# Score operand rows of the attention and row-max phases placed four partitions apart, with the query tiles moved to a longer-lived allocation

A Trainium2 kernel in raw Bass, reviewed for correctness before it was run.

## The reference

~~~python
import numpy as np
import jax
import jax.numpy as jnp
def _softmax(x, axis=-1):
    return jax.nn.softmax(x, axis=axis)
def _gelu(x):
    return jax.nn.gelu(x, approximate=True)
def _silu(x):
    return jax.nn.silu(x)
def _sigmoid(x):
    return jax.nn.sigmoid(x)
def _layernorm(x, axis=-1, eps=1e-5):
    m = jnp.mean(x, axis=axis, keepdims=True)
    v = jnp.var(x, axis=axis, keepdims=True)
    return (x - m) / jnp.sqrt(v + eps)
def _scatter_add(tgt, idx, src, axis=0):
    return tgt.at[idx].add(src)
def _segment_sum(src, seg, n):
    return jax.ops.segment_sum(src, seg, n)
kernel_name = 'mk_adj_resnorm_d4_adj_128_ca932c'
def setup_inputs(seed: int = 0):
    np.random.seed(seed)
    _w = jnp.asarray
    def _rec_inputs():
        import jax
        import jax.numpy as jnp
        _gk = jax.random.key(seed)
        x = -0.000929 + 1 * jax.random.normal(jax.random.fold_in(_gk, 1), (3327, 128), jnp.float32)
        _a = jax.random.bernoulli(jax.random.fold_in(_gk, 2), 0.00120228, (3327, 3327))
        _a = jnp.logical_or(_a, jnp.swapaxes(_a, -1, -2))
        _a = jnp.logical_or(_a, jnp.eye(3327, dtype=bool))
        _af = _a.astype(jnp.float32)
        _af = _af * jax.random.uniform(jax.random.fold_in(_gk, 3), (3327, 3327), jnp.float32, 0.05, 1)
        adj = _af
        return x, adj
    x, adj = _rec_inputs()
    def _L0_gnn_setup():
        import jax, jax.numpy as jnp
        import numpy as np
        N = 8192
        IN_F = 128
        OUT_F = 128
        key = jax.random.key(seed)
        k1, k2, k3, k4 = jax.random.split(key, 4)
        x = jax.random.normal(k1, (N, IN_F), dtype=jnp.float32)
        adj = jax.random.uniform(k2, (N, N), dtype=jnp.float32)
        lim = 1.0 / np.sqrt(IN_F)
        W = jax.random.uniform(k3, (OUT_F, IN_F), dtype=jnp.float32, minval=-lim, maxval=lim)
        b = jax.random.uniform(k4, (OUT_F,), dtype=jnp.float32, minval=-lim, maxval=lim)
        return {'x': x, 'adj': adj, 'W': W, 'b': b}
    _L0_gnn_all = _L0_gnn_setup()
    _L0_gnn_in = {k: v for k, v in _L0_gnn_all.items() if k in ('W', 'b', )}
    del _L0_gnn_all
    def _L1_gnn_setup():
        import jax, jax.numpy as jnp
        import numpy as np
        N = 1024
        D = 128
        H = 8
        key = jax.random.key(seed)
        ks = jax.random.split(key, 7)
        s = (D * H) ** (-0.5)
        return {'x': jax.random.normal(ks[0], (N, D), dtype=jnp.float32), 'spatial_encoding': jax.random.normal(ks[1], (N, N), dtype=jnp.float32), 'edge_encoding': jax.random.normal(ks[2], (N, N), dtype=jnp.float32), 'Wq': jax.random.normal(ks[3], (D * H, D), dtype=jnp.float32) * s, 'Wk': jax.random.normal(ks[4], (D * H, D), dtype=jnp.float32) * s, 'Wv': jax.random.normal(ks[5], (D * H, D), dtype=jnp.float32) * s, 'Wo': jax.random.normal(ks[6], (D, D * H), dtype=jnp.float32) * s}
    _L1_gnn_all = _L1_gnn_setup()
    _L1_gnn_in = {k: v for k, v in _L1_gnn_all.items() if k in ('Wq', 'Wk', 'Wv', 'Wo', )}
    del _L1_gnn_all
    def _L2_gnn_setup():
        import jax, jax.numpy as jnp
        import numpy as np
        N = 8192
        F = 128
        U = 128
        EDGE_P = 0.002
        def adj_norm(adj):
            a_hat = adj + jnp.eye(adj.shape[0], dtype=adj.dtype)
            d_inv_sqrt = jax.lax.rsqrt(jnp.sum(a_hat, axis=-1))
            return a_hat * d_inv_sqrt[:, None] * d_inv_sqrt[None, :]
        key = jax.random.key(seed)
        k1, k2, k3 = jax.random.split(key, 3)
        a = (jax.random.uniform(k1, (N, N)) < EDGE_P).astype(jnp.float32)
        adj = jnp.maximum(a, a.T)
        x = jax.random.normal(k2, (N, F), dtype=jnp.float32)
        W = jax.random.normal(k3, (F, U), dtype=jnp.float32) * 0.05
        b = jnp.zeros((U,), dtype=jnp.float32)
        return {'x': x, 'adj': adj, 'W': W, 'b': b}
    _L2_gnn_all = _L2_gnn_setup()
    _L2_gnn_in = {k: v for k, v in _L2_gnn_all.items() if k in ('W', 'b', )}
    del _L2_gnn_all
    def _L3_gnn_setup():
        import jax, jax.numpy as jnp
        import numpy as np
        N = 8192
        IN_DIM = 128
        OUT_DIM = 128
        DENSITY = 0.01
        key = jax.random.key(seed)
        kx, ka, kw, ks, kd = jax.random.split(key, 5)
        x = jax.random.normal(kx, (N, IN_DIM), dtype=jnp.float32) * 0.1
        adj_matrix = (jax.random.uniform(ka, (N, N)) < DENSITY).astype(jnp.float32)
        adj_matrix = jnp.maximum(adj_matrix, jnp.eye(N, dtype=jnp.float32))
        weight = jax.random.normal(kw, (OUT_DIM, IN_DIM), dtype=jnp.float32) * 0.05
        att_src = jax.random.normal(ks, (1, OUT_DIM), dtype=jnp.float32) * 0.1
        att_dst = jax.random.normal(kd, (1, OUT_DIM), dtype=jnp.float32) * 0.1
        return {'x': x, 'adj_matrix': adj_matrix, 'weight': weight, 'att_src': att_src, 'att_dst': att_dst}
    _L3_gnn_all = _L3_gnn_setup()
    _L3_gnn_in = {k: v for k, v in _L3_gnn_all.items() if k in ('weight', 'att_src', 'att_dst', )}
    del _L3_gnn_all
    return {
        "x": x,
        "adj": adj,
        "L0_gnn_W": _L0_gnn_in["W"],
        "L0_gnn_b": _L0_gnn_in["b"],
        "L1_gnn_Wq": _L1_gnn_in["Wq"],
        "L1_gnn_Wk": _L1_gnn_in["Wk"],
        "L1_gnn_Wv": _L1_gnn_in["Wv"],
        "L1_gnn_Wo": _L1_gnn_in["Wo"],
        "L2_gnn_W": _L2_gnn_in["W"],
        "L2_gnn_b": _L2_gnn_in["b"],
        "L3_gnn_weight": _L3_gnn_in["weight"],
        "L3_gnn_att_src": _L3_gnn_in["att_src"],
        "L3_gnn_att_dst": _L3_gnn_in["att_dst"],
    }
def reference(x, adj, L0_gnn_W, L0_gnn_b, L1_gnn_Wq, L1_gnn_Wk, L1_gnn_Wv, L1_gnn_Wo, L2_gnn_W, L2_gnn_b, L3_gnn_weight, L3_gnn_att_src, L3_gnn_att_dst):
    import jax
    import jax.numpy as jnp
    def _L0_gnn_ref(x, adj, W, b):
        import jax, jax.numpy as jnp
        import numpy as np
        N = 8192
        IN_F = 128
        OUT_F = 128
        h = x @ W.T + b
        a = adj + jnp.eye(adj.shape[0], dtype=adj.dtype)
        rowsum = a.sum(axis=1)
        r_inv_sqrt = jnp.where(rowsum > 0, rowsum ** (-0.5), 0.0)
        a_norm = a * r_inv_sqrt[:, None] * r_inv_sqrt[None, :]
        return a_norm @ h
    def _L1_gnn_ref(x, spatial_encoding, edge_encoding, Wq, Wk, Wv, Wo):
        import jax, jax.numpy as jnp
        import numpy as np
        N = 1024
        D = 128
        H = 8
        n, d = x.shape
        h = Wq.shape[0] // d
        scale = d ** (-0.5)
        q = (x @ Wq.T).reshape(d, n, h)
        k = (x @ Wk.T).reshape(d, n, h)
        v = (x @ Wv.T).reshape(d, n, h)
        a = jnp.einsum('dnh,dmh->dnm', q, k) * scale
        a = a + spatial_encoding + edge_encoding
        a = jax.nn.softmax(a, axis=2)
        out = jnp.einsum('dnm,dmh->dnh', a, v)
        out = out.reshape(n, h * d)
        return out @ Wo.T
    def _L2_gnn_ref(x, adj, W, b):
        import jax, jax.numpy as jnp
        import numpy as np
        N = 8192
        F = 128
        U = 128
        EDGE_P = 0.002
        def adj_norm(adj):
            a_hat = adj + jnp.eye(adj.shape[0], dtype=adj.dtype)
            d_inv_sqrt = jax.lax.rsqrt(jnp.sum(a_hat, axis=-1))
            return a_hat * d_inv_sqrt[:, None] * d_inv_sqrt[None, :]
        adj_n = adj_norm(adj)
        h = adj_n @ x
        h = h @ W + b
        return jax.nn.relu(h)
    def _L3_gnn_ref(x, adj_matrix, weight, att_src, att_dst):
        import jax, jax.numpy as jnp
        import numpy as np
        N = 8192
        IN_DIM = 128
        OUT_DIM = 128
        DENSITY = 0.01
        H = x @ weight.T
        alpha_src = jnp.sum(H * att_src[0], axis=-1)
        alpha_dst = jnp.sum(H * att_dst[0], axis=-1)
        C = alpha_src[None, :] + alpha_dst[:, None]
        Tau = adj_matrix.T * jnp.exp(jnp.maximum(0.2 * C, C))
        att_weights = Tau / jnp.sum(Tau, axis=1, keepdims=True)
        Z = adj_matrix.T * att_weights @ H
        return Z
    x = _layernorm(x + _L0_gnn_ref(x, adj, L0_gnn_W, L0_gnn_b), axis=-1)
    x = _layernorm(x + _L1_gnn_ref(x, adj, adj, L1_gnn_Wq, L1_gnn_Wk, L1_gnn_Wv, L1_gnn_Wo), axis=-1)
    x = _layernorm(x + _L2_gnn_ref(x, adj, L2_gnn_W, L2_gnn_b), axis=-1)
    x = _layernorm(x + _L3_gnn_ref(x, adj, L3_gnn_weight, L3_gnn_att_src, L3_gnn_att_dst), axis=-1)
    return x
_drawn_inputs = setup_inputs
def setup_inputs(seed=0):
    import zlib
    import numpy as np
    out = dict(_drawn_inputs(seed))
    spreads = {'L2_gnn_b': (0.0, 0.1)}
    factors = {'L1_gnn_Wq': 8.0, 'L1_gnn_Wk': 8.0, 'L1_gnn_Wv': 8.0, 'L1_gnn_Wo': 8.0}
    for name, (base, spread) in spreads.items():
        noise = np.random.default_rng([zlib.crc32(name.encode()), seed]).standard_normal(out[name].shape)
        drawn = base * np.exp(spread * noise) if base else spread * noise
        out[name] = jnp.asarray(drawn.astype(out[name].dtype))
    for name, factor in factors.items():
        out[name] = (out[name] * factor).astype(out[name].dtype)
    return out
~~~

## The kernel before

This version passed the check below.

Parts that the change does not touch are left out, as marked.

~~~python
from contextlib import ExitStack
import concourse.bass as bass
from concourse import mybir
F32 = mybir.dt.float32
F32R = mybir.dt.float32r
I32 = mybir.dt.int32
ALU = mybir.AluOpType
ACT = mybir.ActivationFunctionType
AX = mybir.AxisListType
P = 128
N = 3327
F = 128
BLOCKS = -(-N // P)
NP = BLOCKS * P
FULL = (BLOCKS - 1) * P
LAST = N - FULL
HALF = BLOCKS // 2
HEADS = 8
BATCHES = 128
QCOLS = HEADS * F
VG = HEADS + 1
SCALE = float(F) ** -0.5
EPS = 1e-5
BANK = 512
SPLITS = 2
PARTS = SPLITS * HEADS
KROWS = SPLITS * PARTS
SCORE_ROWS = KROWS + SPLITS
LOWER = P // 2
GROUPS = NP * P
VROWS = NP + 2
LOAD = 16
PART_BUFS = 3
NAT_BUFS = 4
TURN_BUFS = 3
EDGE_LOADS = 3
TILE_BUFS = 3
ACC_BUFS = 3
O_BUFS = 6
DEN_COLS = 6 * P
LEAK = 0.2
CHUNKS = ((24, 2), (0, 8), (8, 8), (16, 8))
ACROSS = 8
WIDTH = ACROSS * P
SHARE = WIDTH // 4
DVE_SLOTS = 2
ADJ_SLOTS = BLOCKS + 2
PHASES = ((0, 6), (1, 64), (0, 5), (2, 64), (0, 5), (3, 64))
AHEAD = BLOCKS // 2
FEW_BACK, KEYS_BACK = 15, (8, 4)
FEW_SLOTS, KEYS_SLOTS, AHEAD_STEP = 7, 4, 2
FINISH_AT = 9
HIGH, BOUND, ADJ_BOUND = 30.0, 40.0, 5.0
ROOT_GUESS, ROOT_STEPS = 1597463007.0, 3
LOW_BLOCKS = 12
X_AT = 2
ROUND = 1.0001
POOL_BLOCKS = (0, 3, 6, 9, 13, 16, 19, 22)
SETS = ((1, 2), (4, 5), (7, 8), (10, 11, 12), (14, 15), (17, 18), (20, 21), (23, 24, 25))
RING = 4
# ... lines 61 to 67 left out
class Memory:
# ... lines 69 to 75 left out
    def sb(self, name, shape, dt=F32):
        return self.stack.enter_context(self.nc.sbuf_tensor(name, list(shape), dt))
    def sem(self, name):
        self.used.append(self.nc.alloc_semaphore(name))
# ... lines 80 to 92 left out
class RowNorm:
# ... lines 94 to 99 left out
    def blocks(self, t):
        return range(self.group * t, self.group * (t + 1))
    def columns(self, tile, t):
        return tile[:, self.group * t:self.group * (t + 1)]
    def moments_of(self, nc, link, x, t):
# ... lines 105 to 133 left out
class Projection:
    def __init__(self, mem):
        self.x_t = mem.sb("qkv_x_t", [P, NP])
        self.x_two = mem.sb("qkv_x_two", [P, BLOCKS // 2, 2, P])
        self.w_t = mem.sb("wqkv_t", [P, 3 * HEADS * P])
def adjacency_phase(nc, keep, x_in, w0, b0, b2, att_src, att_dst, adj, adj_t, factors, o_rows, layer, proj):
    regular = adj[0:FULL].rearrange("(i p) m -> i p m", p=P)
    flat_t = adj_t.rearrange("i p j q -> i p (j q)")
    with ExitStack() as stack:
# ... lines 143 to 176 left out
        def _(sp):
            def load(i):
                b = i % NAT_BUFS
                if i < BLOCKS - 1:
                    sp.dma_start(nat[b][:, 0:N], regular[i]).then_inc(loaded[b], LOAD)
                else:
                    sp.wait_ge(last_zeroed, 1)
                    sp.dma_start(nat[b][0:112, 0:N], adj[FULL:FULL + 112]).then_inc(loaded[b], LOAD)
                    sp.dma_start(nat[b][112:LAST, 0:N], adj[FULL + 112:N]).then_inc(loaded[b], LOAD)
            def load_x():
                sp.wait_ge(zeroed, 2)
# ... lines 188 to 192 left out
            def load_kept():
                sp.dma_start(keep.bias2[:, :], b2.partition_broadcast(P)).then_inc(kept_loaded, LOAD)
                sp.dma_start(keep.att_src[:, :], att_src[0].partition_broadcast(P)).then_inc(kept_loaded, LOAD)
                sp.dma_start(keep.att_dst[:, :], att_dst.rearrange("a f -> f a")).then_inc(kept_loaded, LOAD)
                sp.dma_start(o_rows[:, N * P:NP * P], tail[:, :]).then_inc(kept_loaded, LOAD)
            def keep_factors(i):
                sp.wait_ge(made, 2 * i + 2)
# ... lines 200 to 227 left out
        def _(pe):
# ... lines 229 to 252 left out
            pe.wait_ge(ident_made, 2)
            pe.wait_ge(padded, NAT_BUFS)
            for i in range(BLOCKS):
                b = i % NAT_BUFS
# ... lines 257 to 302 left out
        def _(pool):
            nc.gpsimd.memset(keep.ident[:, :], 0.0).then_inc(ident_made, 1)
            pool.wait_ge(ident_made, 1)
            nc.gpsimd.affine_select(out=keep.ident[:, :], in_=keep.ident[:, :], compare_op=ALU.not_equal,
# ... lines 307 to 309 left out
        def _(dve):
            v = nc.vector
            link = Chain(dve, chain)
            def column(tile, i):
                return tile[:, i:i + 1]
            def sum_row(i):
                b = i % NAT_BUFS
                dve.wait_ge(loaded[b], loads_of(i))
                v.reduce_sum(column(keep.rowsum, i), nat[b][:, 0:N], AX.X).then_inc(summed, 1)
                dve.wait_ge(summed, i + 1)
                link(v.tensor_scalar(column(keep.rowsum, i), column(keep.rowsum, i), 1.0, None, ALU.add))
# ... lines 321 to 348 left out
            for b in range(NAT_BUFS):
                v.memset(nat[b][:, N:NP], 0.0).then_inc(padded, 1)
            for i in range(BLOCKS):
                if i == X_AT + 1:
# ... lines 353 to 373 left out
                if i == BLOCKS - NAT_BUFS:
                    dve.wait_ge(turned[1], step(BLOCKS - 1 - NAT_BUFS) + 1)
                    dve.wait_ge(squared, BLOCKS - NAT_BUFS)
                    v.memset(nat[last][96:P, :], 0.0).then_inc(last_zeroed, 1)
            for i in range(BLOCKS - 2, BLOCKS):
                join(i)
def first_phase(nc, keep, adj_t, weights, layer, proj):
    x, z, deg = keep.x, layer.z, keep.deg0
    pairs, upper = BLOCKS // 2, BLOCKS - 1
    with ExitStack() as stack:
# ... lines 384 to 459 left out
        def _(dve):
# ... lines 461 to 464 left out
            for i in range(BLOCKS):
# ... lines 466 to 470 left out
                if b:
                    dve.wait_ge(done, min(i + 1, upper))
                    norm.moments_of(nc, link, x, t)
                    norm.scale(nc, dve, link, x, t)
def projection_phase(nc, keep, proj, parts_of, norms_of, v_ext):
    x_t, w_t = proj.x_t, proj.w_t.rearrange("p (n h c) -> p n h c", n=3, h=HEADS)
    with ExitStack() as stack:
# ... lines 478 to 494 left out
        def by_head(flat):
            return flat.rearrange("p (h c) -> p h c", h=HEADS)
        def part(b, s, odd):
            return parts[b][:, s, :, odd, :].bitcast(F32R)
        def v_bank(h, rows):
# ... lines 500 to 532 left out
        def _(pe):
            pe.wait_ge(padded, 2)
            for u in range(units):
                for odd in range(2):
# ... lines 537 to 553 left out
        def _(act):
            act.wait_ge(ones_set, 2)
            for u in range(units):
# ... lines 557 to 559 left out
                for odd in range(2):
                    n = 2 * u + odd
                    act.wait_ge(projected, n + 1)
                    nc.scalar.activation(part(b, 0, odd), by_head(slot(n)), ACT.Copy).then_inc(rounded, 1)
                    if n >= 2:
                        act.wait_ge(normed, n - 1)
# ... lines 566 to 568 left out
                if g is not None:
# ... lines 570 to 572 left out
                    for h in range(HEADS):
                        act.wait_ge(v_projected, HEADS * g + h + 1)
                        nc.scalar.activation(v_rows[g % 2][:, 0:end - begin, h], v_bank(h, end - begin), ACT.Copy
                                             ).then_inc(v_copied, 1)
        @block.gpsimd
        def _(pool):
            for b in range(2):
                nc.gpsimd.memset(v_rows[b][:, :, HEADS:VG], 1.0).then_inc(ones_set, 1)
        @block.vector
        def _(dve):
            v = nc.vector
            v.memset(proj.x_two[:, units // 2 - 1, 1, P - 1:P], 0.0).then_inc(padded, 1)
            v.memset(x_t[:, N:NP], 0.0).then_inc(padded, 1)
            for u in range(units):
                b = u % PART_BUFS
                if u >= PART_BUFS:
                    dve.wait_ge(stored[b], u // PART_BUFS * 2 * LOAD)
                for odd in range(2):
                    n = 2 * u + odd
                    dve.wait_ge(rounded, n + 1)
                    dve.wait_ge(squared, n + 1)
                    v.tensor_tensor(part(b, 1, odd), by_head(slot(n)), part(b, 0, odd), ALU.subtract).then_inc(rested, 1)
                    v.reduce_sum(norm[b][:, odd, :], square[odd][:, :, :].rearrange("p h c -> p c h"), AX.X
                                 ).then_inc(normed, 1)
def by_batch(parts):
    return bass.AP(parts.tensor, 0, [[N, BATCHES], [GROUPS, PARTS], [1, NP]])
def load_k(sp, tile, row, k_d, sem):
    for a in range(SPLITS):
        sp.dma_start(tile[row + PARTS * a:row + PARTS * (a + 1), :], k_d).then_inc(sem, LOAD)
def load_q(sp, tile, row, n, q_d, sem):
    for a in range(KROWS // HEADS):
        s = a // SPLITS
        sp.dma_start(tile[row + HEADS * a:row + HEADS * (a + 1), 0:n], q_d[HEADS * s:HEADS * (s + 1)]).then_inc(sem, LOAD)
K_LOADS, Q_LOADS = SPLITS, KROWS // HEADS
def row_max_phase(nc, keep, adj, k_parts, q_parts, top, k_rows):
    k_of, q_of = by_batch(k_parts), by_batch(q_parts)
    with ExitStack() as stack:
        mem = Memory(nc, stack)
        nat = mem.sb("max_nat", [P, NP])
        k_tile = [k_rows[b][0:KROWS, :] for b in range(2)]
        q_tile = [mem.sb(f"max_q{b}", [KROWS, P]) for b in range(2)]
        junk = [mem.sb(f"max_junk{b}", [P, BANK]) for b in range(2)]
        segs = [mem.sb(f"max_segs{b}", [P, 8]) for b in range(2)]
        row_top = top.rearrange("p (i d) -> p i d", d=BATCHES)
        padded, loaded = mem.sem("max_padded"), mem.sems("max_loaded", 2)
        nat_loaded, nat_scaled = mem.sem("max_nat_loaded"), mem.sem("max_nat_scaled")
        scored, maxed = mem.sems("max_scored", 8), mem.sems("max_maxed", 8)
        topped, top_turned, top_copied = mem.sems("max_topped", 2), mem.sem("max_top_turned"), mem.sem("max_top_copied")
        ps = keep.ps
        pairs = BATCHES // 2
        blocks_of = [(j, min(4, 24 - j)) for j in range(0, 24, 4)] + [(24, 1), (25, 1)]
        block = stack.enter_context(nc.Block())
        @block.sync
        def _(sp):
            sp.wait_ge(padded, 1)
            with sp.Fori(0, BLOCKS) as i:
                for b in range(2):
                    sp.wait_ge(topped[b], i * pairs)
                sp.dma_start(nat[0:112, 0:N], adj[bass.ds(i * P, 112)]).then_inc(nat_loaded, LOAD)
                sp.dma_start(nat[112:127, 0:N], adj[bass.ds(i * P + 112, 15)]).then_inc(nat_loaded, LOAD)
                last_row = nc.s_assert_within(i * P + (P - 1) - i // (BLOCKS - 1), P - 1, N - 1,
                                              skip_runtime_bounds_check_because="i // 25 is 1 for the last i alone")
                sp.dma_start(nat[127:P, 0:N], adj[bass.ds(last_row, 1)]).then_inc(nat_loaded, LOAD)
                with sp.Fori(0, pairs) as t:
                    for b in range(2):
                        d = 2 * t + b
                        sp.wait_ge(topped[b], i * pairs + t)
                        load_k(sp, k_tile[b], 0, k_of[d], loaded[b])
                        load_q(sp, q_tile[b], 0, P, q_of[d, :, bass.ds(i * P, P)], loaded[b])
        @block.tensor
        def _(pe):
            with pe.Fori(0, BLOCKS) as i:
                with pe.Fori(0, pairs) as t:
                    for b in range(2):
                        pe.wait_ge(loaded[b], (i * pairs + t + 1) * ((K_LOADS + Q_LOADS) * LOAD))
                        for s, (j, n) in enumerate(blocks_of):
                            pe.wait_ge(maxed[s], i * BATCHES + 2 * t + b)
                            nc.tensor.matmul(ps[:, BANK * s:BANK * s + n * P], q_tile[b][:, :].bitcast(F32R),
                                             k_tile[b][:, P * j:P * (j + n)].bitcast(F32R),
                                             start=True, stop=True).then_inc(scored[s], 1)
            for b in range(2):
                pe.wait_ge(topped[b], BLOCKS * pairs)
            for i in range(BLOCKS):
                ins = nc.tensor.transpose(ps[:, P * i:P * (i + 1)], row_top[:, i, :], keep.ident[:, :])
            ins.then_inc(top_turned, 1)
        @block.gpsimd
        def _(pool):
            nc.gpsimd.memset(nat[:, N:NP], 0.0).then_inc(padded, 1)
        @block.scalar
        def _(act):
            act.wait_ge(padded, 1)
            with act.Fori(0, BLOCKS) as i:
                act.wait_ge(nat_loaded, (i + 1) * (3 * LOAD))
                nc.scalar.activation(nat[:, :], nat[:, :], ACT.Copy, scale=2.0 / SCALE).then_inc(nat_scaled, 1)
        @block.vector
        def _(dve):
            v = nc.vector
            with dve.Fori(0, BLOCKS) as i:
                with dve.Fori(0, pairs) as t:
                    for b in range(2):
                        count = i * BATCHES + 2 * t + b
                        ready = count + 1
                        scaled = i + 1
                        for value in (count, ready, scaled):
                            dve.compute_val(value)
                        for s, (j, n) in enumerate(blocks_of):
                            cols = n * P if j < BLOCKS - 1 else LAST
                            dve.wait_ge(padded, 1)
                            if b == 0 and s == 0:
                                dve.wait_ge(nat_scaled, scaled)
                            dve.wait_ge(scored[s], ready)
                            if s >= 2:
                                dve.wait_ge(maxed[s - 2], ready)
                            elif s < 2:
                                dve.wait_ge(maxed[6 + s], count)
                            v.tensor_tensor_reduce(
                                out=junk[s % 2][:, 0:cols], in0=ps[:, BANK * s:BANK * s + cols],
                                in1=nat[:, P * j:P * j + cols], scale=1.0, scalar=-3.0e38, op0=ALU.add,
                                op1=ALU.max, accum_out=segs[b][:, s:s + 1]).then_inc(maxed[s], 1)
                        for s in range(8):
                            dve.wait_ge(maxed[s], ready)
                        v.reduce_max(row_top[:, bass.ds(i, 1), bass.ds(2 * t + b, 1)].rearrange("p a d -> p (a d)"),
                                     segs[b][:, :], AX.X).then_inc(topped[b], 1)
            dve.wait_ge(top_turned, 1)
            v.tensor_copy(top[:, 0:N], ps[:, 0:N]).then_inc(top_copied, 1)
            v.memset(top[:, N:NP], 0.0)
def bound_phase(nc, keep, q_norms, k_norms, top, flag, ring, k_tile):
    with ExitStack() as stack:
        mem = Memory(nc, stack)
        q_len, k_len = mem.sb("b_q_len", [P, N]), mem.sb("b_k_len", [P, N])
        k_top, small = mem.sb("b_k_top", [P, 1]), mem.sb("b_small", [P, 2])
        most, all_most = mem.sb("b_most", [P, 2]), mem.sb("b_all_most", [P, 2])
        k_loaded, q_loaded = mem.sem("b_k_loaded"), mem.sem("b_q_loaded")
        squared, rooted = mem.sem("b_squared"), mem.sem("b_rooted")
        mosts, most_known, chain = mem.sem("b_mosts"), mem.sem("b_most_known"), mem.sem("b_chain")
        block = stack.enter_context(nc.Block())
        @block.sync
        def _(sp):
            sp.dma_start(k_len[:, :], k_norms[0:BATCHES * N].rearrange("(d n) -> d n", n=N)).then_inc(k_loaded, LOAD)
            sp.dma_start(q_len[:, :], q_norms[0:BATCHES * N].rearrange("(d n) -> d n", n=N)).then_inc(q_loaded, LOAD)
            for j in range(BLOCKS):
                ring.load(sp, 0, j, True)
        @block.vector
        def _(dve):
            v = nc.vector
            link = Chain(dve, chain)
            v.memset(top[:, N:NP], 0.0)
            v.reduce_max(most[:, 1:2], keep.squares[:, :], AX.X).then_inc(mosts, 1)
            dve.wait_ge(k_loaded, LOAD)
# ... lines 722 to 725 left out
            v.reduce_max(most[:, 0:1], q_len[:, :], AX.X).then_inc(mosts, 1)
            link(v.tensor_scalar(top[:, 0:N], q_len[:, :], ROUND, HIGH / SCALE, ALU.mult, ALU.subtract))
            link(v.tensor_scalar(top[:, 0:N], top[:, 0:N], 0.0, None, ALU.max))
            dve.wait_ge(most_known, 1)
            link(v.tensor_scalar(small[:, 0:1], all_most[:, 0:1], BOUND / (SCALE * ROUND), None, ALU.is_le))
            link(v.tensor_scalar(small[:, 1:2], all_most[:, 1:2], ADJ_BOUND * ADJ_BOUND, None, ALU.is_le))
            link(v.tensor_tensor(small[:, 0:1], small[:, 0:1], small[:, 1:2], ALU.mult))
            link(v.tensor_copy(flag[:, :], small[:, 0:1]))
        @block.scalar
        def _(act):
            act.wait_ge(squared, 1)
            nc.scalar.activation(q_len[:, :], q_len[:, :], ACT.Sqrt).then_inc(rooted, 1)
        @block.gpsimd
        def _(pool):
            for b in range(2):
                nc.gpsimd.memset(k_tile[b][:, :], 1.0)
                nc.gpsimd.memset(ring.keys(0)[b], 1.0)
            pool.wait_ge(mosts, 2)
            nc.gpsimd.partition_all_reduce(all_most[:, :], most[:, :], P, bass.bass_isa.ReduceOp.max).then_inc(most_known, 1)
def shift_phase(nc, keep, top, q_shift):
    with ExitStack() as stack:
        mem = Memory(nc, stack)
        part = [mem.sb(f"s_part{s}", [P, NP]) for s in range(SPLITS)]
        rounded, rested, stored = mem.sem("s_rounded"), mem.sem("s_rested"), mem.sem("s_stored")
        block = stack.enter_context(nc.Block())
        @block.sync
        def _(sp):
            sp.wait_ge(rounded, 1)
            sp.dma_start(q_shift[0], part[0][:, :]).then_inc(stored, LOAD)
            sp.wait_ge(rested, 1)
            sp.dma_start(q_shift[1], part[1][:, :]).then_inc(stored, LOAD)
            sp.wait_ge(stored, SPLITS * LOAD)
        @block.vector
        def _(dve):
            v = nc.vector
            v.tensor_scalar(part[0][:, :].bitcast(F32R), top[:, :], -1.0, None, ALU.mult).then_inc(rounded, 1)
            dve.wait_ge(rounded, 1)
            v.scalar_tensor_tensor(out=part[1][:, :].bitcast(F32R), in0=top[:, :], scalar=-1.0,
                                   in1=part[0][:, :].bitcast(F32R), op0=ALU.mult, op1=ALU.subtract).then_inc(rested, 1)
def many(c):
    return ACROSS // CHUNKS[c][1]
class AdjRing:
# ... lines 768 to 777 left out
    def block(self, p, j):
        width = CHUNKS[PHASES[p][0]][1] * P
        at = WIDTH * self.slot(p, j) + (width * (j % 4) if width < WIDTH else 0)
        return self.tile[:, at:at + width]
    def keys(self, p):
        starts = [WIDTH * ((self.base(p) - back) % ADJ_SLOTS) for back in KEYS_BACK]
        return [self.tile[:, at:at + NP] for at in starts]
    def load(self, sp, p, j, factored):
        first, nb = CHUNKS[PHASES[p][0]]
        of = self.adj_t[first:first + nb, :, j, :]
        if factored and j in POOL_BLOCKS:
            of = self.factors[first:first + nb, :, POOL_BLOCKS.index(j), :]
        sp.dma_start(self.block(p, j).rearrange("p (i q) -> p i q", q=P), of.rearrange("i p q -> p i q")
                     ).then_inc(self.loaded[j], LOAD)
    def ready(self, p, factored):
        return (p + 1 if factored else p + 2) * LOAD
def attention_phase(nc, keep, ring, k_tile, pool_blocks, k_parts, q_parts, q_shift, v_ext, o_rows):
    k_of, q_of = by_batch(k_parts), by_batch(q_parts)
    v_of = bass.AP(v_ext.tensor, VROWS * VG + (BATCHES - 1) * BLOCKS * VG,
                   [[(VROWS - BLOCKS) * VG, BATCHES], [VROWS * VG, P], [1, VG * BLOCKS]])
    o_of = bass.AP(o_rows.tensor, 0, [[N, BATCHES], [GROUPS, VG], [1, NP]])
    shift_of = q_shift.rearrange("s d n -> d s n")
    name = f"a{len(pool_blocks)}_"
    units = 2 * BLOCKS
    by_pool = [j in pool_blocks for j in range(BLOCKS)]
    n_pool = len(pool_blocks)
    n_dve = BLOCKS - n_pool
    pool_rank = [sum(by_pool[:j]) for j in range(BLOCKS)]
    dve_rank = [j - pool_rank[j] for j in range(BLOCKS)]
    rows_of = [P] * (BLOCKS - 1) + [LAST]
    if n_pool:
        sets, slots, pool_slots = SETS, RING, 4
# ... lines 810 to 827 left out
    last_phase = len(PHASES) - 1
    chunk_of = [c for c, _ in PHASES]
    pairs_before = [sum(n for _, n in PHASES[:p]) for p in range(len(PHASES) + 1)]
    first_of = [2 * sum(n for c, n in PHASES[:p] if c == chunk_of[p]) for p in range(len(PHASES))]
    per_load = (K_LOADS + Q_LOADS + 1) * LOAD
    def loads_of(p):
        several = many(chunk_of[p]) > 1
        return per_load * (1 + several), LOAD if several and p else 0
    loads_before = [sum(n * loads_of(k)[0] + loads_of(k)[1] for k, (_, n) in enumerate(PHASES[:p]))
                    for p in range(len(PHASES))]
    def loads_to(p, pair):
        per, extra = loads_of(p)
        return (pair - pairs_before[p] + 1) * per + (loads_before[p] + extra)
    with ExitStack() as stack:
        mem = Memory(nc, stack)
        q_tile = [mem.sb(f"{name}q{b}", [P, WIDTH // 2]) for b in range(2)]
        v_tile = [mem.sb(f"{name}v{b}", [P, 4, BLOCKS, VG]) for b in range(2)]
        dve_probs = [mem.sb(f"{name}probs{n}", [P, set_size[n] * WIDTH]) for n in range(slots)]
        pool_probs = [mem.sb(f"{name}pool_probs{b}", [P, WIDTH]) for b in range(pool_slots)]
        o_tile = [mem.sb(f"{name}o{b}", [P, SHARE]) for b in range(2)]
        loaded = [mem.sems(f"{name}loaded{b}_", 2) for b in range(2)]
        v_loaded, cleared = mem.sems(name + "v_loaded", 2), mem.sem(name + "cleared")
        scores_ready = mem.sems(name + "scores_ready", 2)
        added, sums_exped, scores_exped, multiplied, batch_summed = (mem.sem(name + x) for x in (
            "added", "sums_exped", "scores_exped", "multiplied", "batch_summed"))
        warm = mem.sb(name + "warm", [P, 1])
        acc_read, stored = mem.sem(name + "acc_read"), mem.sems(name + "stored", 2)
        ps = keep.ps
        halves_of_rows = ((LOWER, BANK), (0, 0))
        keys = [[(k_tile[b], ring.keys(p)[b]) for b in range(2)] for p in range(len(PHASES))]
        per_store = 4 * LOAD
        acc = [ps[:, BANK * (6 + b):BANK * (6 + b) + SHARE] for b in range(2)]
        def score_place(j):
            return 2 * BANK * (DVE_SLOTS if by_pool[j] else dve_rank[j] % DVE_SLOTS)
        def score(j):
            return ps[:, score_place(j):score_place(j) + WIDTH]
        def sums_of(k):
            b, j = divmod(k, BLOCKS)
            return dve_probs[(b * n_sets + set_of[j]) % slots][:, 0:len(sets[set_of[j]]) * WIDTH]
        def probs(k):
# ... lines 868 to 874 left out
        def adj_of(p, j):
            block = ring.block(p, j)
            return block.unsqueeze(1).to_broadcast([P, 4, SHARE]) if many(chunk_of[p]) > 1 else block
        block = stack.enter_context(nc.Block())
        @block.sync
        def _(sp):
            def load(p, d, b):
                c = chunk_of[p]
                at, half = CHUNKS[c][0] * P, WIDTH // 2
                for (row, bank), sem in zip(halves_of_rows, loaded[b]):
                    if many(c) == 1:
                        first = at + (half if bank else 0)
                        given = [(d, k_tile[b], q_tile[b][:, :], slice(first, first + half))]
                    else:
                        given = [(4 * d + (2 if bank else 0) + n, keys[p][b][n], q_tile[b][:, SHARE * n:SHARE * (n + 1)],
                                  slice(at, at + SHARE)) for n in range(2)]
                    for batch, k_to, q_to, cols in given:
                        width = cols.stop - cols.start
                        load_k(sp, k_to, row, k_of[batch], sem)
                        load_q(sp, q_to, row, width, q_of[batch, :, cols], sem)
                        sp.dma_start(q_to[row + KROWS:row + SCORE_ROWS, 0:width], shift_of[batch, :, cols]
                                     ).then_inc(sem, LOAD)
            def set_ones(p, b):
                for (row, bank), sem in zip(halves_of_rows, loaded[b]):
                    at = slice(row + KROWS, row + SCORE_ROWS)
                    sp.dma_start(keys[p][b][1][at, :], k_tile[b][at, :]).then_inc(sem, LOAD)
            def v_of_unit(c, d):
                return BATCHES - many(c) - many(c) * d
            def load_v(c, v_at, b):
                if many(c) == 1:
                    sp.dma_start(v_tile[b][:, 0, :, :].rearrange("p j h -> p (j h)"), v_of[v_at]).then_inc(v_loaded[b], LOAD)
                else:
                    sp.dma_start(v_tile[b][:, :, :, :].rearrange("p g j h -> p g (j h)"),
                                 v_of[bass.ds(v_at, 4)].rearrange("g p x -> p g x")).then_inc(v_loaded[b], LOAD)
            def used(p, js):
                done = 2 * pairs_before[p + 1] - 1
                for j in js:
                    if by_pool[j]:
                        sp.wait_ge(multiplied, done * n_pool + pool_rank[j] + 1)
                    else:
                        sp.wait_ge(added, done * n_dve + dve_rank[j] + 1)
# ... lines 916 to 922 left out
            def store(p, ready, d, b):
                c = chunk_of[p]
                sp.wait_ge(acc_read, ready)
                for g in range(4):
                    batch, at = (d, CHUNKS[c][0] * P + SHARE * g) if many(c) == 1 else (4 * d + g, CHUNKS[c][0] * P)
                    sp.dma_start(o_of[batch, :, at:at + SHARE], o_tile[b][32 * g:32 * g + VG, :]).then_inc(stored[b], LOAD)
            def next_blocks(p, js):
                for j in js:
                    sp.wait_ge(ring.loaded[j], ring.ready(p, n_pool > 0))
                    ring.load(sp, p + 1, j, n_pool > 0)
            def values(p, u):
# ... lines 934 to 988 left out
            def next_of_few(p, j):
                sp.wait_ge(ring.loaded[j], ring.ready(p, n_pool > 0))
                ring.load(sp, p + 1, j, n_pool > 0)
            def to_many(p):
# ... lines 993 to 1018 left out
            for j in range(BLOCKS):
                sp.wait_ge(ring.loaded[j], ring.ready(0, True))
                if not n_pool:
                    ring.load(sp, 0, j, False)
                    sp.wait_ge(ring.loaded[j], ring.ready(0, False))
            for p in range(last_phase):
                if many(chunk_of[p]) > 1:
# ... lines 1026 to 1119 left out
        def _(pool):
            def multiply(p, pair, first):
                for k in range(units):
                    b, j = divmod(k, BLOCKS)
                    if by_pool[j]:
                        if first and b == 0:
                            pool.wait_ge(ring.loaded[j], ring.ready(p, True))
                        pool.wait_ge(scores_exped, (pair * 2 + b) * n_pool + (pool_rank[j] + 1))
                        nc.gpsimd.tensor_tensor(beside(p, probs(k)), beside(p, probs(k)), adj_of(p, j),
# ... lines 1129 to 1136 left out
        def _(dve):
            v = nc.vector
            def finish(b, done):
                dve.wait_ge(batch_summed, done)
                v.tensor_copy(o_tile[b][:, :], acc[b]).then_inc(acc_read, 1)
            def add(p, pair, first):
                for k in range(units):
                    b, j = divmod(k, BLOCKS)
                    unit = pair * 2 + b
                    if not by_pool[j]:
                        if first and b == 0:
                            dve.wait_ge(ring.loaded[j], ring.ready(p, n_pool > 0))
                        dve.wait_ge(scores_ready[False], unit * n_dve + (dve_rank[j] + 1))
                        v.scalar_tensor_tensor(
# ... lines 1151 to 1163 left out
class Edge:
# ... lines 1165 to 1172 left out
    def load(self, sp, adj, i):
        b = i % EDGE_LOADS
        if i < BLOCKS - 1:
            sp.dma_start(self.nat[b][:, 0:N], adj[P * i:P * (i + 1)]).then_inc(self.loaded[b], LOAD)
        else:
            sp.dma_start(self.nat[b][0:112, 0:N], adj[FULL:FULL + 112]).then_inc(self.loaded[b], LOAD)
            sp.dma_start(self.nat[b][112:LAST, 0:N], adj[FULL + 112:N]).then_inc(self.loaded[b], LOAD)
def output_phase(nc, keep, wo, o_rows, adj_t, w2, second):
    x = keep.x
    rows = o_rows.rearrange("h (i r c) -> i r h c", r=P, c=P)
    pairs = BLOCKS // 2
    with ExitStack() as stack:
# ... lines 1185 to 1282 left out
        def _(dve):
            v = nc.vector
            link = Chain(dve, chain)
            def divide(i):
                row = o[i % O_BUFS]
                dve.wait_ge(loaded[i % O_BUFS], (i // O_BUFS + 1) * LOAD)
                v.reciprocal(inv[i % 2][:, :], row[:, HEADS, :]).then_inc(inverted, 1)
                dve.wait_ge(inverted, i + 1)
                v.tensor_tensor(row[:, 0:HEADS, :], row[:, 0:HEADS, :],
# ... lines 1292 to 1442 left out
def edge_phase(nc, keep, adj, out, edge):
    x, h, dst, src, nat = keep.x, edge.h, edge.dst, edge.src, edge.nat
    with ExitStack() as stack:
# ... lines 1446 to 1483 left out
        def _(pe):
            pe.wait_ge(padded, EDGE_LOADS + 2)
            for i in range(BLOCKS):
                rows, begin, end = rows_of[i], i == 0, i == BLOCKS - 1
# ... lines 1488 to 1530 left out
        def _(pool):
            for b in range(EDGE_LOADS):
                nc.gpsimd.memset(nat[b][:, N:NP], 1.0).then_inc(padded, 1)
            nc.gpsimd.memset(den_of[:, :], 0.0).then_inc(padded, 1)
            nc.gpsimd.memset(ones[:, :], 1.0).then_inc(padded, 1)
        @block.vector
        def _(dve):
            v = nc.vector
            link = Chain(dve, chain)
            v.tensor_scalar(low_src[:, :], src[:, :], LEAK, None, ALU.mult).then_inc(src_ready, 1)
            dve.wait_ge(padded, EDGE_LOADS + 2)
            loads = [0] * EDGE_LOADS
            for i in range(BLOCKS):
# ... lines 1544 to 1578 left out
class Kept:
    def __init__(self, mem):
        self.ps = mem.stack.enter_context(mem.nc.psum_tensor("ps", [P, 8 * BANK], F32))
# ... lines 1582 to 1588 left out
def program(nc, x, adj, w0, b0, wq, wk, wv, wo, w2, b2, w3, att_src, att_dst, out):
    def scratch(name, shape, dt=F32):
        return nc.dram_tensor(name, shape, dt).ap()
    adj_t = scratch("adj_t", (BLOCKS, P, BLOCKS, P))
    q_parts, k_parts = scratch("q_parts", (PARTS, GROUPS)), scratch("k_parts", (PARTS, GROUPS))
    q_norms, k_norms = scratch("q_norms", (GROUPS,)), scratch("k_norms", (GROUPS,))
    q_shift = scratch("q_shift", (SPLITS, BATCHES, NP))
    factors = scratch("factors", (BLOCKS, P, len(POOL_BLOCKS), P))
    v_ext, o_rows = scratch("v_ext", (2 * P, VROWS, VG)), scratch("o_rows", (VG, GROUPS))
    with ExitStack() as stack:
        keep = Kept(Memory(nc, stack))
        with ExitStack() as begin:
            proj = Projection(Memory(nc, begin))
            with ExitStack() as layer:
                first = Layer(Memory(nc, layer), "g0")
                adjacency_phase(nc, keep, x, w0, b0, b2, att_src, att_dst, adj, adj_t, factors, o_rows, first, proj)
                first_phase(nc, keep, adj_t, (wq, wk, wv), first, proj)
            projection_phase(nc, keep, proj, (q_parts, k_parts), (q_norms, k_norms), v_ext)
        with ExitStack() as heads:
            mem = Memory(nc, heads)
            ring = AdjRing(mem, adj_t, factors)
            k_tile = [mem.sb(f"a_k{b}", [P, NP]) for b in range(2)]
            with ExitStack() as bound_stack:
                mem = Memory(nc, bound_stack)
                top = mem.sb("top", [P, NP])
                flag = mem.sb("flag", [P, 1], mybir.dt.int32)
                bound_phase(nc, keep, q_norms, k_norms, top, flag, ring, k_tile)
                bounded = nc.values_load(flag[0:1, 0:1], min_val=0, max_val=1)
                with nc.If(bounded < 1):
                    row_max_phase(nc, keep, adj, k_parts, q_parts, top, k_tile)
                shift_phase(nc, keep, top, q_shift)
            with nc.If(bounded < 1):
                attention_phase(nc, keep, ring, k_tile, (), k_parts, q_parts, q_shift, v_ext, o_rows)
            with nc.Else():
                attention_phase(nc, keep, ring, k_tile, POOL_BLOCKS, k_parts, q_parts, q_shift, v_ext, o_rows)
        with ExitStack() as tail:
            edge = Edge(Memory(nc, tail))
            with ExitStack() as layer:
                second = Layer(Memory(nc, layer), "g2")
                output_phase(nc, keep, wo, o_rows, adj_t, w2, second)
                second_phase(nc, keep, adj_t, adj, w3, second, edge)
            edge_phase(nc, keep, adj, out, edge)
INPUTS = ("x", "adj", "L0_gnn_W", "L0_gnn_b", "L1_gnn_Wq", "L1_gnn_Wk", "L1_gnn_Wv", "L1_gnn_Wo", "L2_gnn_W",
          "L2_gnn_b", "L3_gnn_weight", "L3_gnn_att_src", "L3_gnn_att_dst")
def kernel(**inputs):
    import numpy as np
    import concourse.bacc as bacc
    from concourse.bass_utils import run_bass_kernel_spmd
    nc = bacc.Bacc("TRN2", target_bir_lowering=False, num_devices=1, dynamic_dma_scratch_size=4096)
    arrays, args = {}, []
    for name in INPUTS:
        a = np.ascontiguousarray(inputs[name])
        arrays["in_" + name] = a
        args.append(nc.dram_tensor("in_" + name, a.shape, mybir.dt.from_np(a.dtype), kind="ExternalInput").ap())
    args.append(nc.dram_tensor("out", (N, F), F32, kind="ExternalOutput").ap())
# ... lines 1644 to 1647 left out
~~~

## The change

The key and query rows for the score matmuls used to sit on 34 adjacent partitions of each half, so each small DMA reached few SBUF ports. The change places the rows of one DMA four partitions apart across the 64 partitions of a half, with the two shift rows in a third lane. Lanes that hold no operand get zero on the query side, so contracting over all 64 rows leaves the scores as they were. The query tiles therefore move next to the key tiles and are zeroed once, in the bound phase.

~~~diff
--- before.py
+++ after.py
@@ -24,10 +24,11 @@
 BANK = 512
 SPLITS = 2
 PARTS = SPLITS * HEADS
 KROWS = SPLITS * PARTS
-SCORE_ROWS = KROWS + SPLITS
 LOWER = P // 2
+SCORE_ROWS = LOWER
+SPREAD, SHIFT_AT = 4, 2
 GROUPS = NP * P
 VROWS = NP + 2
 LOAD = 16
 PART_BUFS = 3
@@ -595,23 +596,27 @@
                     v.reduce_sum(norm[b][:, odd, :], square[odd][:, :, :].rearrange("p h c -> p c h"), AX.X
                                  ).then_inc(normed, 1)
 def by_batch(parts):
     return bass.AP(parts.tensor, 0, [[N, BATCHES], [GROUPS, PARTS], [1, NP]])
+def spread(tile, row, first, n):
+    at = row + first % SPREAD + SPREAD * (first // SPREAD)
+    return tile[at:at + SPREAD * (n - 1) + 1:SPREAD, :]
 def load_k(sp, tile, row, k_d, sem):
     for a in range(SPLITS):
-        sp.dma_start(tile[row + PARTS * a:row + PARTS * (a + 1), :], k_d).then_inc(sem, LOAD)
+        sp.dma_start(spread(tile, row, a, PARTS), k_d).then_inc(sem, LOAD)
 def load_q(sp, tile, row, n, q_d, sem):
     for a in range(KROWS // HEADS):
-        s = a // SPLITS
-        sp.dma_start(tile[row + HEADS * a:row + HEADS * (a + 1), 0:n], q_d[HEADS * s:HEADS * (s + 1)]).then_inc(sem, LOAD)
+        s, part = divmod(a, SPLITS)
+        sp.dma_start(spread(tile, row, s + SPREAD * HEADS * part, HEADS)[:, 0:n], q_d[HEADS * s:HEADS * (s + 1)]
+                     ).then_inc(sem, LOAD)
 K_LOADS, Q_LOADS = SPLITS, KROWS // HEADS
 def row_max_phase(nc, keep, adj, k_parts, q_parts, top, k_rows):
     k_of, q_of = by_batch(k_parts), by_batch(q_parts)
     with ExitStack() as stack:
         mem = Memory(nc, stack)
         nat = mem.sb("max_nat", [P, NP])
-        k_tile = [k_rows[b][0:KROWS, :] for b in range(2)]
-        q_tile = [mem.sb(f"max_q{b}", [KROWS, P]) for b in range(2)]
+        k_tile = [k_rows[b][0:SCORE_ROWS, :] for b in range(2)]
+        q_tile = [mem.sb(f"max_q{b}", [SCORE_ROWS, P]) for b in range(2)]
         junk = [mem.sb(f"max_junk{b}", [P, BANK]) for b in range(2)]
         segs = [mem.sb(f"max_segs{b}", [P, 8]) for b in range(2)]
         row_top = top.rearrange("p (i d) -> p i d", d=BATCHES)
         padded, loaded = mem.sem("max_padded"), mem.sems("max_loaded", 2)
@@ -656,9 +661,12 @@
                 ins = nc.tensor.transpose(ps[:, P * i:P * (i + 1)], row_top[:, i, :], keep.ident[:, :])
             ins.then_inc(top_turned, 1)
         @block.gpsimd
         def _(pool):
-            nc.gpsimd.memset(nat[:, N:NP], 0.0).then_inc(padded, 1)
+            nc.gpsimd.memset(nat[:, N:NP], 0.0)
+            for b in range(2):
+                nc.gpsimd.memset(q_tile[b][:, :], 0.0)
+            nc.gpsimd.memset(junk[0][:, 0:1], 0.0).then_inc(padded, 1)
         @block.scalar
         def _(act):
             act.wait_ge(padded, 1)
             with act.Fori(0, BLOCKS) as i:
@@ -695,9 +703,9 @@
                                      segs[b][:, :], AX.X).then_inc(topped[b], 1)
             dve.wait_ge(top_turned, 1)
             v.tensor_copy(top[:, 0:N], ps[:, 0:N]).then_inc(top_copied, 1)
             v.memset(top[:, N:NP], 0.0)
-def bound_phase(nc, keep, q_norms, k_norms, top, flag, ring, k_tile):
+def bound_phase(nc, keep, q_norms, k_norms, top, flag, ring, k_tile, q_tile):
     with ExitStack() as stack:
         mem = Memory(nc, stack)
         q_len, k_len = mem.sb("b_q_len", [P, N]), mem.sb("b_k_len", [P, N])
         k_top, small = mem.sb("b_k_top", [P, 1]), mem.sb("b_small", [P, 2])
@@ -737,8 +745,9 @@
             nc.scalar.activation(q_len[:, :], q_len[:, :], ACT.Sqrt).then_inc(rooted, 1)
         @block.gpsimd
         def _(pool):
             for b in range(2):
+                nc.gpsimd.memset(q_tile[b][:, :], 0.0)
                 nc.gpsimd.memset(k_tile[b][:, :], 1.0)
                 nc.gpsimd.memset(ring.keys(0)[b], 1.0)
             pool.wait_ge(mosts, 2)
             nc.gpsimd.partition_all_reduce(all_most[:, :], most[:, :], P, bass.bass_isa.ReduceOp.max).then_inc(most_known, 1)
@@ -790,9 +799,9 @@
         sp.dma_start(self.block(p, j).rearrange("p (i q) -> p i q", q=P), of.rearrange("i p q -> p i q")
                      ).then_inc(self.loaded[j], LOAD)
     def ready(self, p, factored):
         return (p + 1 if factored else p + 2) * LOAD
-def attention_phase(nc, keep, ring, k_tile, pool_blocks, k_parts, q_parts, q_shift, v_ext, o_rows):
+def attention_phase(nc, keep, ring, k_tile, q_tile, pool_blocks, k_parts, q_parts, q_shift, v_ext, o_rows):
     k_of, q_of = by_batch(k_parts), by_batch(q_parts)
     v_of = bass.AP(v_ext.tensor, VROWS * VG + (BATCHES - 1) * BLOCKS * VG,
                    [[(VROWS - BLOCKS) * VG, BATCHES], [VROWS * VG, P], [1, VG * BLOCKS]])
     o_of = bass.AP(o_rows.tensor, 0, [[N, BATCHES], [GROUPS, VG], [1, NP]])
@@ -839,9 +848,8 @@
         per, extra = loads_of(p)
         return (pair - pairs_before[p] + 1) * per + (loads_before[p] + extra)
     with ExitStack() as stack:
         mem = Memory(nc, stack)
-        q_tile = [mem.sb(f"{name}q{b}", [P, WIDTH // 2]) for b in range(2)]
         v_tile = [mem.sb(f"{name}v{b}", [P, 4, BLOCKS, VG]) for b in range(2)]
         dve_probs = [mem.sb(f"{name}probs{n}", [P, set_size[n] * WIDTH]) for n in range(slots)]
         pool_probs = [mem.sb(f"{name}pool_probs{b}", [P, WIDTH]) for b in range(pool_slots)]
         o_tile = [mem.sb(f"{name}o{b}", [P, SHARE]) for b in range(2)]
@@ -891,14 +899,14 @@
                     for batch, k_to, q_to, cols in given:
                         width = cols.stop - cols.start
                         load_k(sp, k_to, row, k_of[batch], sem)
                         load_q(sp, q_to, row, width, q_of[batch, :, cols], sem)
-                        sp.dma_start(q_to[row + KROWS:row + SCORE_ROWS, 0:width], shift_of[batch, :, cols]
+                        sp.dma_start(spread(q_to, row, SHIFT_AT, SPLITS)[:, 0:width], shift_of[batch, :, cols]
                                      ).then_inc(sem, LOAD)
             def set_ones(p, b):
                 for (row, bank), sem in zip(halves_of_rows, loaded[b]):
-                    at = slice(row + KROWS, row + SCORE_ROWS)
-                    sp.dma_start(keys[p][b][1][at, :], k_tile[b][at, :]).then_inc(sem, LOAD)
+                    sp.dma_start(spread(keys[p][b][1], row, SHIFT_AT, SPLITS), spread(k_tile[b], row, SHIFT_AT, SPLITS)
+                                 ).then_inc(sem, LOAD)
             def v_of_unit(c, d):
                 return BATCHES - many(c) - many(c) * d
             def load_v(c, v_at, b):
                 if many(c) == 1:
@@ -1607,21 +1615,22 @@
         with ExitStack() as heads:
             mem = Memory(nc, heads)
             ring = AdjRing(mem, adj_t, factors)
             k_tile = [mem.sb(f"a_k{b}", [P, NP]) for b in range(2)]
+            q_tile = [mem.sb(f"a_q{b}", [P, WIDTH // 2]) for b in range(2)]
             with ExitStack() as bound_stack:
                 mem = Memory(nc, bound_stack)
                 top = mem.sb("top", [P, NP])
                 flag = mem.sb("flag", [P, 1], mybir.dt.int32)
-                bound_phase(nc, keep, q_norms, k_norms, top, flag, ring, k_tile)
+                bound_phase(nc, keep, q_norms, k_norms, top, flag, ring, k_tile, q_tile)
                 bounded = nc.values_load(flag[0:1, 0:1], min_val=0, max_val=1)
                 with nc.If(bounded < 1):
                     row_max_phase(nc, keep, adj, k_parts, q_parts, top, k_tile)
                 shift_phase(nc, keep, top, q_shift)
             with nc.If(bounded < 1):
-                attention_phase(nc, keep, ring, k_tile, (), k_parts, q_parts, q_shift, v_ext, o_rows)
+                attention_phase(nc, keep, ring, k_tile, q_tile, (), k_parts, q_parts, q_shift, v_ext, o_rows)
             with nc.Else():
-                attention_phase(nc, keep, ring, k_tile, POOL_BLOCKS, k_parts, q_parts, q_shift, v_ext, o_rows)
+                attention_phase(nc, keep, ring, k_tile, q_tile, POOL_BLOCKS, k_parts, q_parts, q_shift, v_ext, o_rows)
         with ExitStack() as tail:
             edge = Edge(Memory(nc, tail))
             with ExitStack() as layer:
                 second = Layer(Memory(nc, layer), "g2")
~~~

## The check

The check is the build for the chip, then a run in the instruction-level simulator with its race detector on. The run must end, and the outputs must be finite and agree with the reference within bounds. The ways it can end:

A. it passes
B. a data race: two accesses to the same memory (SBUF, PSUM or DRAM) that nothing orders, a PSUM bank conflict among them
C. a semaphore race: a wait that different increments can meet, or an increment or clear that is not ordered with a wait and can change what the wait sees
D. deadlock or hang: instructions wait on each other for ever, whether the build finds the cycle, the simulator stops, or the run times out
E. NaN or inf turns up in an output or on the way
F. wrong values: finite, but they differ from the reference by more than the check allows
G. a read of memory that was never written or still holds another tile's data, or an access out of bounds
H. the build refuses the kernel: no space, an operand or instruction that the hardware rules do not allow, or a check of the builder such as low-precision accumulation
I. the chip stops the program with an error

## The review, before the run

**Row mapping.** `spread(tile, row, first, n)` starts at `row + first % 4 + 4 * (first // 4)` and steps by 4.
- `load_k` with a = 0, 1 fills lanes 0 and 1, slots 0 to 15, with the 16 key parts.
- `load_q` passes `s + 32 * part`, so query part s goes to lane s, slots 8·part to 8·part+7.
- Lane s, slot 8·part+h therefore pairs q_s[h] with k_part[h]. These are the same four products per head as before.
- The shift goes to rows 2 and 6 of the half.
- The highest row is 64+1+60 = 125 and the largest slice stop is 126. Everything stays in bounds, and the two halves do not meet.

**Rows that carry nothing.** The matmul should now contract 64 rows.
- On the query side, `memset(q_tile[b][:, :], 0.0)` covers all 512 columns. Later DMAs write only lanes 0 and 1 and rows 2 and 6 of each half, so the rest stays zero through every phase.
- On the key side, `k_tile` is all 1.0 from the bound phase and only lanes 0 and 1 are overwritten. Rows 2 and 6 therefore still multiply the shift by one.

**Ring key tiles: the least trusted place.** `ring.keys(0)` is set to ones in full.
- In phases 2 and 4, `set_ones` restores only rows 2 and 6 of each half. The remaining lane 2 and lane 3 rows hold whatever the ring held.
- That is harmless if the bytes are finite, since the query is zero there. It is fatal if they were never written, since a read of memory that was never written fails the check (G).
- A wide phase loads 26 of 28 slots, each [128, 1024] in full. A key tile covers 3.25 slots.
- `base` and `slot` are not shown. An advance that puts the keys on slots the previous wide phase loaded is safe. A base step of 13 or 26 slots does this.
- Only a small advance onto the two free slots could expose the partly written end of a phase-0 key tile.

**Ordering of those stale rows.** The adjacency DMA raises `ring.loaded[j]`, and DVE or Pool waits on it. They raise `added` or `multiplied`, and `used` makes SP wait on that before keys are loaded. PE then waits on `loaded[b]`. The chain covers whole slots, so the extra rows need no new edge. The next ring load already writes all 128 partitions after the same matmuls.

**Counts.** `load_k` still issues 2 DMAs and `load_q` 4, plus one shift and one `set_ones` per half. `per_load` and `extra` are unchanged. In row-max, (2+4)·16 per trip still matches.

**Row-max.** `padded` is now raised once, by a dummy memset on `junk[0]` behind three unsignalled Pool memsets.
- The Trainium skill's GPSIMD Engine Reference says each core goes in order and an instruction completes when all eight are done. The last increment therefore covers the earlier memsets.
- SP waits for it before loading q, and DVE waits for it before writing `junk`.
- The drawn inputs probably skip this branch. Query elements have a deviation near 0.25·√128 ≈ 2.8, which gives a largest norm product near 300 against 40/0.0884 ≈ 452. Adjacency rows have about nine entries, well under 25 in squares.

**Strided partitions in DMA.** Dim 0 steps four partitions and the later dim stays inside a row. The Trainium skill's DMA: Bandwidth & Descriptors faults only partition steps in later dims. Compute operands remain unit-step slices. The interleaved DMAs touch disjoint rows, so a byte-exact detector sees no overlap. One that used bounding ranges would complain.

**Space.** `q_tile` moves 4 KiB to the outer stack, so the attention total is unchanged. The bound phase holds about 114.7 + 26.6 + 4.1 + 13.3 + 26.6 KB plus the kept tiles, which is below the attention phase. The move is needed so that the zeros outlive the bound phase.

**PE rows.** Starts 0 and 64 with 64 rows are legal, and the halves still go to separate banks.

Chances: A 80, B 5, C 1, D 1, E 3, F 2, G 2, H 5, I 1.

Forecast: A.

## The result

The version passed the check. It also gave the right result on a Trainium2 chip.

## Which parts matter

Each of these was run through the same check:

- the change without its part at lines 612 to 660 (from `k_tile = [k_rows[b][0:KROWS, :] for b in range(2)]`) of the kernel before: was refused by the build ("IndexError: slice (Some(0), Some(61), Some(4)) for dimension 0 is out of range [0, 32] for [32, 3328] /   line 630, in row_max_phase: @block.sync /   line 645, in _: load_k(sp, k_tile[b], 0, k_of[d], loaded[b])")
- the change without its part at lines 895 to 900 (from `sp.dma_start(q_to[row + KROWS:row + SCORE_ROWS, 0:width], shift_of[bat`) of the kernel before: was refused by the build ("AssertionError: in_.size() = 512, out.size() = 8192 in_.shape = (2, 256), out.shape = (32, 256) /   line 1630, in program: attention_phase(nc, keep, ring, k_tile, q_tile, (), k_parts, q_parts, q_shift, v_ext, o_rows) /   line 887, in attention_phase: @block.sync")

## Why

The version passed the check and also gave the right result on a Trainium2 chip.

**Products.** `spread` puts query part s on lane s, slots 8·part to 8·part+7, because `load_q` passes `s + SPREAD * HEADS * part`. `load_k` fills slots 0 to 15 of lanes 0 and 1 with the same 16 parts. Each head keeps its four products, as in the earlier layout. Swapping s and part in that argument would have paired the wrong rows and given finite wrong scores (not run).

**Bounds and views.** The 16 rows of one key load now reach row 60 of a half in lane 0 and row 61 in lane 1. The run without the row-max part decides this place. With the key view still cut to `KROWS`, the build refused with "slice (Some(0), Some(61), Some(4)) for dimension 0 is out of range [0, 32]". The view therefore has to be widened to take in row 61, and `SCORE_ROWS`, now 64, does so.

**The shift rows.** With `SCORE_ROWS` at 64, the old slice `q_to[row + KROWS:row + SCORE_ROWS, 0:width]` names 32 rows rather than 2. The run without that part was refused with "in_.size() = 512, out.size() = 8192". The new call writes rows 2 and 6 of each half. On the key side those rows hold ones, from the bound phase or from `set_ones`.

**Idle rows.** The query side is zeroed in full by `nc.gpsimd.memset(q_tile[b][:, :], 0.0)`, and later loads touch only lanes 0 and 1 and rows 2 and 6. The zeros survive because `q_tile` now lives on the `heads` stack. A query tile still allocated inside `attention_phase` and not zeroed there would have had idle rows that nothing sets; whatever bytes lay there, NaN in the simulator where memory was never written, would have entered the scores unless the read was refused (not run).

In the ring key tiles, idle rows hold ones or old bytes of adjacency or `factors` blocks. Any finite value times zero is harmless, while a byte never written is NaN in the simulator. Both arms of the `If` run `attention_phase`, so the pass shows that no such NaN reached the output. The lines of `base` and `slot` that explain it are left out.

**Ordering.** The `q_tile` memset has no increment of its own. It stands before the `partition_all_reduce` on the same Pool queue, whose increment of `most_known` DVE waits for before it writes `flag`. It also precedes the end of the bound block, as the existing `k_tile` memset does.

In row-max, `padded` is raised once, by the dummy memset after the real ones. SP, ACT and DVE each wait for 1. Leaving the increment on the `nat` memset alone would have left the query zeroing, which comes after it, unordered with the loads (not run).

**Counts.** Each key, query, shift and ones load is still the same number of DMAs, so `per_load` and the row-max product of 6 and `LOAD` still match.

**Not settled.** Nothing shown says which arm of the `If` ran, so the row-max phase may have been built and never executed. No timing is shown.

## On a chip

The chip run gave the right result, so the paths that this data took gave right values in that run. If the bound held, the row-max phase and its single `padded` increment were not exercised on the chip; this rests on the `nc.If(bounded < 1)` in the code, and nothing shown says which arm ran.

## The review in hindsight

The forecast of A was right. Two steps decided it: the row-by-row count showing that lane s, slot 8·part+h pairs the same query and key parts as before, and the argument that zero query rows make any finite key byte harmless.

The review named the ring key tiles as the least trusted place and stated conditions that the bytes there must meet, that they have been written and are finite. It could not close this from the code, since `base` and `slot` are left out; the pass closed it.

It has one real gap. It explained the move of `q_tile` by saying the zeros must outlive the bound phase, but never said what orders that unsignalled memset before the query loads in attention. The later `most_known` increment on the same queue and the existing `k_tile` memset in the same block were there to quote.

## What to carry to other kernels

When operand rows are spread out and the gaps join the contraction, check that one side of every gap row is zero and that the other side has been written and holds finite values. Check too that the zeroed buffer outlives every phase that relies on the zeros. When a size constant, or the layout it used to describe, changes, visit every slice that uses it: here two places left unchanged were each refused by the build.
